# A change to a kernel

A Trainium2 kernel in raw Bass. Each change is traced through the code before it is run; then its result is given, and at the end why.

## The inputs

From the reference program:

~~~python
kernel_name = 'mk_seq_preln_d1_jaxref_r4_3ba65b'
~~~

The reference program's inputs, by name, type and shape:

~~~text
L0_attn_x: float32 [32, 512, 256]
L0_attn_Wq: float32 [256, 256]
L0_attn_bq: float32 [256]
L0_attn_Wk: float32 [256, 256]
L0_attn_bk: float32 [256]
L0_attn_Wv: float32 [256, 256]
L0_attn_bv: float32 [256]
L0_attn_Wo: float32 [256, 256]
L0_attn_bo: float32 [256]
L0_attn_W1: float32 [256, 1024]
L0_attn_b1: float32 [1024]
L0_attn_W2: float32 [1024, 256]
L0_attn_b2: float32 [256]
L0_attn_ln1_w: float32 [256]
L0_attn_ln1_b: float32 [256]
L0_attn_ln2_w: float32 [256]
L0_attn_ln2_b: float32 [256]
L0_ffn_tile_sigs: float32 [8, 32]
L0_ffn_W: float32 [8, 256, 256]
L0_ffn_b: float32 [8, 256]
~~~

## The kernel

This version passes the check below. Parts that the changes do not touch are left out, as marked.

~~~python
from contextlib import ExitStack
import math
import numpy as np
import concourse.bass as bass
from concourse import mybir
F32 = mybir.dt.float32
F32R = mybir.dt.float32r
I32 = mybir.dt.int32
U32 = mybir.dt.uint32
ALU = mybir.AluOpType
ACT = mybir.ActivationFunctionType
AX_X = mybir.AxisListType.X
P = 128
NB, L, D = 32, 512, 256
NT = L // P
KD = D // P
NH, HD = 16, 16
NPAIR = NH // 2
DFF = 1024
NM = DFF // P
NE, DPOS = 8, 32
WINDOW = 128
EPS = 1e-5
SCALE = 1.0 / math.sqrt(HD)
MASKED = -3.0e38
LOWEST = float(np.finfo(np.float32).min)
# ... lines 27 to 30 left out
DOWN_AT = (0, 0, 1, 2, 2, 4, 6, 7)
ACT_K = (4,)
SLOTS = 16
QUADS = P // SLOTS
RUN = NB // QUADS
assert RUN == NT
DEPTH = 8
AHEAD = 4
NUNIT = -(-((L + NE * (SLOTS - 1)) // SLOTS) // DEPTH) * DEPTH
NCOL = NUNIT + 2 * DEPTH
EMPTY = float(1 << 20)
# ... lines 42 to 47 stand in the diff
    parts["ident"] = np.eye(P)
    q, k = r[:, None], r[None, :]
    parts["mask"] = np.concatenate([np.where(k >= q, 0.0, MASKED), np.where(k <= q, 0.0, MASKED)], 1)
    for name, stack, part in (("sel_qh", Q_STACK, "hi"), ("sel_ql", Q_STACK, "lo"),
                              ("sel_kh", K_STACK, "hi"), ("sel_kl", K_STACK, "lo")):
        m = np.zeros((P, NPAIR // KD, P))
        for p in range(NPAIR // KD):
            for par in range(2):
                for c in range(3):
                    if stack[c] == part:
                        for d in range(HD):
                            m[2 * HD * p + HD * par + d, p, 64 * par + HD * c + d] = 1.0
        parts[name] = m.reshape(P, -1)
    kcol = np.zeros((P, 1))
    for par in range(2):
        kcol[64 * par + MAX_ROW:64 * par + MAX_ROW + 2] = -1.0
# ... lines 64 to 69 left out
    parts["first_row"] = (L * RUN * (r % QUADS))[:, None] + L * np.arange(RUN)[None, :] - 1
    parts["position_plus_1"] = r[:, None] + P * np.arange(NT)[None, :] + 1
    parts["expert_rank"] = np.broadcast_to(NE - np.arange(NE), (P, NT, NE)).reshape(P, -1)
    pos = np.arange(L, dtype=np.float32)[:, None]
# ... lines 74 to 76 left out
    code = np.zeros((L, DPOS), np.float32)
    code[:, 0::2], code[:, 1::2] = np.sin(ang), np.cos(ang)
    codeT = np.zeros((P, L))
# ... lines 80 to 84 left out
        cols += a.shape[1]
    return np.ascontiguousarray(np.concatenate(list(parts.values()), 1).astype(np.float32)), at
def build(nc, x, Wq, bq, Wk, bk, Wv, bv, Wo, bo, W1, b1, W2, b2, ln1_w, ln1_b, ln2_w, ln2_b,
          sigs, We, be, consts, at, scratch, out):
    ctx = ExitStack()
    with ctx:
        def sb(name, shape, dt=F32):
            return ctx.enter_context(nc.sbuf_tensor(name, shape, dt))
        def sem(name):
            return ctx.enter_context(nc.semaphore(name))
        score_bank = [ctx.enter_context(nc.psum_tensor(f"score_bank{i}", [P, 512], F32)) for i in range(4)]
# ... lines 96 to 102 stand in the diff
        minus_one_rows = sb("minus_one_rows", [P, 1])
        wqkv_h = sb("wqkv_h", [P, KD, 3 * D], F32R)
        wqkv_l = sb("wqkv_l", [P, KD, 3 * D], F32R)
        wo_h = sb("wo_h", [P, KD, D], F32R)
        wo_l = sb("wo_l", [P, KD, D], F32R)
        w1_h = sb("w1_h", [P, KD, DFF], F32R)
        w1_l = sb("w1_l", [P, KD, DFF], F32R)
        w2 = sb("w2", [P, NM, D])
        qkv_bias = sb("qkv_bias", [P, 6])
        b1_col = sb("b1_col", [P, NM])
        ln_col = sb("ln_col", [P, 4, KD])
        bo_row = sb("bo_row", [P, D])
        b2_row = sb("b2_row", [P, D])
        minus_half = sb("minus_half", [P, 2, NT])
        x_in = sb("x_in", [P, NT, D])
        normed = sb("normed", [P, NT, D])
        x1 = sb("x1", [P, NT, D])
        x_b2 = sb("x_b2", [P, NT, D])
        x2 = sb("x2", [P, NT, D])
        y = sb("y", [P, NT, D])
        ctxn = normed
        nT_h = sb("nT_h", [P, KD, L], F32R)
# ... lines 125 to 134 stand in the diff
        hidden = sb("hidden", [P, NM, L])
        maxT = sb("maxT", [16, L])
        row_max = sb("row_max", [P, NT, NH])
        max_parts = sb("max_parts", [P, NT, 2, 2, 2, 4])
        max_hi = sb("max_hi", [P, NT, 2, 2, 4], F32R)
        inv_sum = sb("inv_sum", [P, NT, NH])
        stats1 = sb("stats1", [P, NT, 6])
        mv1 = sb("mv1", [P, NT, 2])
        stats2 = sb("stats2", [P, NT, 6])
        mv2 = sb("mv2", [P, NT, 2])
        var1 = sb("var1", [P, 2, NT])
# ... lines 146 to 158 left out
        assert NH * VW + HD >= (NH - 1) * VW + 32
        staged = probs[:, :, :].rearrange("p a b -> p (a b)")
        stage2 = hidden[:, :, :].rearrange("p a b -> p (a b)")
        wqkv_raw = staged[:, 0:KD * 3 * D].rearrange("p (k n) -> p k n", k=KD)
        wo_raw = staged[:, 1536:1536 + KD * D].rearrange("p (k n) -> p k n", k=KD)
# ... lines 164 to 167 left out
        assert ncst <= NM * L
# ... lines 169 to 171 left out
        loaded = sem("loaded")
        dve_step = sem("dve_step")
        pool_step = sem("pool_step")
# ... lines 175 to 195 left out
        sel_ready = counted("sel_ready", 2 * NPAIR)
        qsel_done = counted("qsel_done", NPAIR)
        ksel_done = counted("ksel_done", NPAIR - len(ACT_K))
        ksel_by_act = counted("ksel_by_act", len(ACT_K))
        s_ready = counted("s_ready", NH)
        max_done = counted("max_done", NH)
# ... lines 202 to 205 left out
        sT_ready = counted("sT_ready", NPAIR * NT)
        exp_done = counted("exp_done", NPAIR * NT)
        probs_ready = counted("probs_ready", NPAIR)
        ctx_ready = counted("ctx_ready", 4)
# ... lines 210 to 216 left out
        x2_done = counted("x2_done", 2)
# ... lines 218 to 238 left out
        def until(eng, s, b, k):
            eng.wait_ge(s, b * PER[id(s)] + k)
# ... lines 241 to 252 left out
        p2_mv = sem("p2_mv")
        p2_std = sem("p2_std")
        p2_rstd = sem("p2_rstd")
        p2_scale = sem("p2_scale")
        p2_norm = sem("p2_norm")
        p2_nT = sem("p2_nT")
        p2_nTh = sem("p2_nTh")
        p2_nTl = sem("p2_nTl")
        p2_y = sem("p2_y")
        p2_scatter_rows = sem("p2_scatter_rows")
        p2_out = sem("p2_out")
# ... lines 264 to 272 stand in the diff
        BIAS_LO = 32
        all_ones = sb("all_ones", [P, P], F32R)
        rows_in = [(stage2, staged)[i // AHEAD][:, RUN * D * (i % AHEAD):RUN * D * (i % AHEAD + 1)]
                   .rearrange("p (j d) -> p j d", j=RUN) for i in range(DEPTH)]
        rows_out = [y, x2]
        unit_normed = [normed, x1]
        p2_banks = [ffn_bank, score_bank[0:2]]
        p2_T = [(nT_h, nT_l), (cn_h, cn_l)]
        b_wide = route[:, 16:16 + KD * P].rearrange("p (k n) -> p k n", k=KD)
        at_small = 16 + KD * P
        r_score, r_cand, r_onehot = (route[:, at_small + i:at_small + i + NT * NE]
                                     .rearrange("p (c e) -> p c e", e=NE) for i in (0, 32, 64))
# ... lines 285 to 301 left out
        def _(sp):
            sp.dma_start(x_in[:, :, :], x_rows[0]).then_inc(x_loaded, 16)
            sp.dma_start(cst, consts).then_inc(loaded, 16)
            sp.dma_start(wqkv_raw[:, :, 0:D], Wq.rearrange("(k p) n -> p k n", p=P)).then_inc(loaded, 16)
            sp.dma_start(wqkv_raw[:, :, D:2 * D], Wk.rearrange("(k p) n -> p k n", p=P)).then_inc(loaded, 16)
            sp.dma_start(wqkv_raw[:, :, 2 * D:], Wv.rearrange("(k p) n -> p k n", p=P)).then_inc(loaded, 16)
# ... lines 308 to 316 left out
            for row, v in ((bo_row, bo), (b2_row, b2)):
                sp.dma_start(row[:, :], v.partition_broadcast(P)).then_inc(loaded, 16)
            sp.dma_start(route[0:DPOS, 0:NE], sigs.rearrange("t p -> p t"), allow_slow_non_contiguous=True).then_inc(loaded, 16)
            sp.dma_start(ident[:, :], consts[:, at["ident"][0]:at["ident"][1]]).then_inc(loaded, 16)
            def attention(b, ahead):
                if ahead:
                    until(sp, x_used, b, 1)
                    sp.dma_start(x_in[:, :, :], x_rows[b + 1]).then_inc(x_loaded, 16)
                for half in range(2):
                    until(sp, maxT_done, b, half + 1)
                    for par in range(2):
                        for part in range(2):
# ... lines 329 to 335 stand in the diff
                until(sp, y_done, c, 2)
                sp.dma_start(y_rows[c], y[:, :, :]).then_inc(y_stored, 16)
                until(sp, y_stored, c, 16)
                sp.sem_inc(y_free, 1)
            sp.sem_inc(y_free, LEAD)
            attention(0, True)
            with sp.Fori(1, NB - 1) as b:
                attention(b, True)
                finish(b - 1)
            attention(NB - 1, False)
            finish(NB - 2)
            until(sp, ctx_ready, NB - 1, 4)
            sp.dma_start(staged[:, 0:HL].rearrange("p (e o d) -> p e o d", e=NE, o=KD),
                         We.rearrange("e (o p) d -> p e o d", p=P)).then_inc(p2_raw, 16)
            for part in (0, BIAS_LO):
                sp.dma_start(bias_raw[part:part + 1, :], be.rearrange("(a e) o -> a (e o)", a=1)).then_inc(p2_raw, 16)
            finish(NB - 1)
        @block.gpsimd
        def _(pool):
            nc.gpsimd.memset(v_ones[:, :, :], 0.0).then_inc(pool_step, 1)
# ... lines 356 to 366 stand in the diff
                apart(pool, "Pool")
                nc.gpsimd.tensor_tensor(scale1[:, :, :], var1[:, :, :], minus_half[:, :, :], ALU.pow)\
                    .then_inc(scale1_step, 1)
                if isinstance(b, int) and b < 2:
                    if b == 1:
                        until(pool, nT_ready, 0, KD)
                else:
                    until(pool, n2T_ready, b - 2, KD)
                    apart(pool, "Pool")
                until(pool, scale1_step, b, 1)
                apart(pool, "Pool")
                for t in range(NT):
                    last = nc.gpsimd.tensor_scalar(normed[:, t, :], x_in[:, t, :], minus_mean1[:, t:t + 1],
                                                   scale1[:, 1, t:t + 1], ALU.add, ALU.mult)
                last.then_inc(n1_ready, 1)
            def norm2(c):
# ... lines 383 to 388 left out
                for t in range(NT):
                    nc.gpsimd.tensor_scalar(normed[:, t, :], x2[:, t, :], minus_mean2[:, t:t + 1], scale2[:, t:t + 1],
                                            ALU.add, ALU.mult).then_inc(n2_ready, 1)
            def residual2(c):
                until(pool, n2_ready, c, NT)
                apart(pool, "Pool")
                nc.gpsimd.tensor_tensor(x2[:, :, :], x2[:, :, :], x_b2[:, :, :], ALU.add).then_inc(residual_ready, 1)
            def residuals(b):
# ... lines 397 to 399 left out
                for t in range(NT):
                    nc.gpsimd.tensor_tensor(x_b2[:, t, :], x_in[:, t, :], b2_row[:, :], ALU.add)
                for t in range(NT):
                    last = nc.gpsimd.tensor_scalar(x1[:, t, :], x_in[:, t, :], minus_mean1[:, t:t + 1],
                                                   scale1[:, 0, t:t + 1], ALU.add, ALU.mult)
                last.then_inc(x_used, 1)
                until(pool, x_used, b, 1)
                apart(pool, "Pool")
                for t in range(NT):
                    last = nc.gpsimd.tensor_tensor(x1[:, t, :], x1[:, t, :], bo_row[:, :], ALU.add)
                last.then_inc(x1_ready, 1)
            def masks(b):
# ... lines 412 to 427 stand in the diff
            norm1(1)
            masks(0)
            with pool.Fori(1, NB - 1) as b:
                norm2(b - 1)
                residual2(b - 1)
                residuals(b)
                norm1(b + 1)
                masks(b)
            norm2(NB - 2)
            residual2(NB - 2)
# ... lines 438 to 442 left out
            def gather(m, i):
                pool.wait_ge(p2_gather_rows, m + 1)
                apart(pool, "Pool")
                nc.gpsimd.indirect_dma_start(
                    rows_in[i].rearrange("p j d -> p (j d)"), None, scratch_runs,
                    bass.IndirectOffsetOnAxis(ap=gather_rows[:, i:i + 1].bitcast(U32), axis=0),
                    bounds_check=L * QUADS - 1, oob_is_err=False).then_inc(p2_gather[i], 16)
            def scatter(n, i):
# ... lines 451 to 454 left out
                for j in range(RUN):
                    nc.gpsimd.indirect_dma_start(
                        out, bass.IndirectOffsetOnAxis(ap=scatter_rows[:, i % 2, j:j + 1].bitcast(U32), axis=0),
                        rows_out[i % 2][:, j, :], None,
                        bounds_check=NB * L - 1, oob_is_err=False).then_inc(p2_scatter[i % 2], 16)
# ... lines 460 to 462 left out
            pool.wait_ge(p2_tr, NE)
# ... lines 464 to 473 left out
        def _(act):
            act.wait_ge(loaded, 16 * NLOAD)
            nc.scalar.activation(route[0:DPOS, 8:16], route[0:DPOS, 0:NE], ACT.Sign).then_inc(sign_done, 1)
            act.wait_ge(ready, 2)
            def round_banks(c, ready_sem, banks, dst, done_sem):
                for k in range(KD):
                    until(act, ready_sem, c, k + 1)
                    nc.scalar.activation(dst[:, k, :], banks[k][:, :], ACT.Copy).then_inc(done_sem, 1)
            def qk_hi(b, g):
                for i in range(2):
                    until(act, qk_ready, b, 2 * g + i + 1)
                    nc.scalar.activation(qk_h[:, i, :], ffn_bank[i][:, :], ACT.Identity,
                                         bias=qkv_bias[:, 2 * i + g:2 * i + g + 1]).then_inc(qkh_done, 1)
            def values(b):
                for u in range(2):
                    until(act, v_ready, b, u + 1)
                    dst = v_ones[:, 2 * u:2 * u + 2, 0:NH * VW].rearrange("p t (h w) -> p t h w", w=VW)[:, :, :, 1:VW]
                    nc.scalar.activation(dst, ffn_bank[u][:, :].rearrange("p (t h d) -> p t h d", t=2, d=HD),
                                         ACT.Copy).then_inc(v_done, 1)
            def stacks_out(b, pairs):
# ... lines 494 to 501 stand in the diff
                                             bias=minus_one_rows[:, 0:1]).then_inc(ksel_by_act, 1)
            def gelu(c, m):
                until(act, up_ready, c, m + 1)
                nc.scalar.activation(hidden[:, m, :], ffn_bank[m % 2][:, :], ACT.Gelu_apprx_tanh,
                                     bias=b1_col[:, m:m + 1]).then_inc(gelu_done, 1)
            def max_out(b, half):
                until(act, maxT_ready, b, half + 1)
                if half == 1:
# ... lines 510 to 522 stand in the diff
                    dst = we_h.rearrange("p e k o -> p (e k o)")[:, 512 * i:512 * i + 512]
                    nc.scalar.activation(dst, score_bank[i % 4][:, :], ACT.Copy).then_inc(p2_hi, 1)
            def iteration(b, c, ahead):
                if b is not None:
                    qk_hi(b, 0)
                    values(b)
                if c is not None:
                    round_banks(c, cT_ready, mix_bank, cn_h, cTh_done)
                if b is None:
                    weights_hi()
                if b is not None:
# ... lines 534 to 537 left out
                if b is not None:
                    stacks_out(b, range(4, NPAIR))
# ... lines 540 to 544 left out
                if b is not None:
                    for p in range(NPAIR):
# ... lines 547 to 557 left out
            def unit_norm(m, i):
# ... lines 559 to 564 left out
                for j in range(RUN):
                    last = nc.scalar.activation(unit_normed[i % 2][:, j, :], rows_in[i % DEPTH][:, j, :], ACT.Identity,
                                                bias=unit_shift[:, i % 2, j:j + 1], scale=unit_scale[:, i % 2, j:j + 1])
                last.then_inc(p2_norm, 1)
            def unit_hi(m, i):
                for k in range(KD):
                    act.wait_ge(p2_nT, m * KD + (k + 1))
                    nc.scalar.activation(p2_T[i % 2][0][:, k, :], mix_bank[k][:, :], ACT.Copy).then_inc(p2_nTh, 1)
# ... lines 573 to 580 left out
        def _(dve):
# ... lines 582 to 586 left out
            def stats(b):
# ... lines 588 to 597 left out
                nc.vector.tensor_scalar(var1[:, 0, :], mv1[:, :, 1], EPS, None, ALU.add)
                nc.vector.tensor_scalar(var1[:, 1, :], mv1[:, :, 1], 1.0 + EPS, EPS * EPS, ALU.mult, ALU.add)\
# ... lines 600 to 604 left out
            nc.vector.tensor_copy(mask[:, :], const("mask"))
# ... lines 606 to 616 left out
            link(nc.vector.tensor_tensor(qkv_bias[:, :], score_bank[0][:, 0:6], qkv_bias[:, :], ALU.add))
# ... lines 618 to 620 left out
            nc.vector.tensor_tensor(b1_col[:, :], score_bank[1][:, 0:NM], b1_col[:, :], ALU.add)
            def spread(a):
                return a.unsqueeze(2).broadcast_to([P, NT, NE])
            rank3 = const("expert_rank").rearrange("p (c e) -> p c e", e=NE)
            link(nc.vector.tensor_copy(r_score, score_bank[3][:, 0:NT * NE].rearrange("p (c e) -> p c e", e=NE)))
# ... lines 626 to 631 left out
            nc.vector.tensor_tensor(bo_row[:, :], score_bank[2][:, 0:D], bo_row[:, :], ALU.add)
            nc.vector.tensor_copy(r_score, score_bank[0][:, 0:NT * NE].rearrange("p (c e) -> p c e", e=NE))
            link(nc.vector.tensor_scalar(r_int[:, 0:NE], score_bank[1][:, 0:NE], float(SLOTS - 1), None, ALU.add))
            link(nc.vector.tensor_scalar(r_int[:, 0:NE], r_int[:, 0:NE], SLOTS.bit_length() - 1, None,
                                         ALU.arith_shift_right))
            nc.vector.tensor_copy(r_groups, r_int[:, 0:NE])
            link(nc.vector.memset(r_start, 0.0))
            for e in range(NE - 1):
                link(nc.vector.tensor_tensor(r_start[:, e + 1:e + 2], r_start[:, e:e + 1], r_groups[:, e:e + 1],
                                             ALU.add))
            link(nc.vector.memset(r_gexp, 0.0))
            for e in range(1, NE):
                link(nc.vector.scalar_tensor_tensor(r_gexp, const("unit_iota"), r_start[:, e:e + 1], r_gexp,
                                                    ALU.is_ge, ALU.add))
            nc.vector.tensor_copy(unit_expert[:, :], r_gexp)
            link(nc.vector.tensor_scalar(r_start, r_start, float(SLOTS), None, ALU.mult))
            link(nc.vector.tensor_tensor(r_score, r_score, r_start.unsqueeze(1).broadcast_to([P, NT, NE]), ALU.add))
            link(nc.vector.tensor_tensor(r_score, r_score, r_onehot, ALU.mult))
            link(nc.vector.tensor_reduce(r_small[:, 0, :], r_score, AX_X, ALU.add))
# ... lines 651 to 654 left out
            link(nc.vector.scalar_tensor_tensor(r_small[:, 2, :], r_small[:, 1, :], -float(SLOTS), r_small[:, 0, :],
                                                ALU.mult, ALU.add))
# ... lines 657 to 663 left out
            nc.vector.tensor_scalar(r_gexp, score_bank[2][:, 0:NCOL], 0.0, EMPTY, ALU.is_equal, ALU.mult)
            link(nc.vector.tensor_scalar(r_tmp, score_bank[2][:, 0:NCOL], float(QUADS), const("first_run"),
                                         ALU.mult, ALU.add))
            link(nc.vector.tensor_tensor(row_index[:, :, 0], r_gexp, r_tmp, ALU.add))
            for j in range(RUN):
                link(nc.vector.scalar_tensor_tensor(row_index[:, :, 1 + j], score_bank[2][:, 0:NCOL],
                                                    const("first_row")[:, j:j + 1], r_gexp, ALU.add, ALU.add))
            nc.vector.memset(max_parts[:, :, :, :, :, :], 0.0).then_inc(ready, 1)
            dve.wait_ge(ready, 2)
            def rest_of_bank(c, k, banks, hi, hi_done, lo, lo_done):
                until(dve, hi_done, c, k + 1)
                nc.vector.tensor_tensor(lo[:, k, :], banks[k][:, :], hi[:, k, :].bitcast(F32), ALU.subtract)\
                    .then_inc(lo_done, 1)
            def rest_of_banks(c, banks, hi, hi_done, lo, lo_done):
                for k in range(KD):
                    rest_of_bank(c, k, banks, hi, hi_done, lo, lo_done)
            def normalise(c):
                for t in range(NT):
                    until(dve, ctxq_ready, c, t + 1)
                    heads = score_bank[t][:, :].rearrange("p (h w) -> p h w", w=32)
                    nc.vector.reciprocal(inv_sum[:, t, :].unsqueeze(2), heads[:, :, 0:1]).then_inc(inv_step, 1)
                for t in range(NT):
                    heads = score_bank[t][:, :].rearrange("p (h w) -> p h w", w=32)
                    until(dve, inv_step, c, t + 1)
                    nc.vector.tensor_tensor(ctxn[:, t, :].rearrange("p (h d) -> p h d", d=HD), heads[:, :, 1:VW],
                                            inv_sum[:, t, :].unsqueeze(2).broadcast_to([P, NH, HD]), ALU.mult)\
                        .then_inc(ctxn_done, 1)
            def qk_lo(b, g, i):
                until(dve, qkh_done, b, 2 * g + i + 1)
                nc.vector.scalar_tensor_tensor(qk_l[:, i, :], ffn_bank[i][:, :],
                                               qkv_bias[:, 2 * i + g:2 * i + g + 1],
                                               qk_h[:, i, :].bitcast(F32), ALU.add, ALU.subtract)\
                    .then_inc(qkl_done, 1)
            def after_attention(c, u):
                until(dve, x1_ready, c, 1)
                until(dve, attn_ready, c, u + 1)
                nc.vector.tensor_tensor(x2[:, 2 * u:2 * u + 2, :].rearrange("p t d -> p (t d)"),
                                        score_bank[2 + u][:, :],
                                        x1[:, 2 * u:2 * u + 2, :].rearrange("p t d -> p (t d)"), ALU.add)\
                    .then_inc(x2_done, 1)
                until(dve, x2_done, c, u + 1)
                for t in range(2 * u, 2 * u + 2):
                    nc.vector.bn_stats(stats2[:, t, :], x2[:, t, :]).then_inc(bn2_step, 1)
            def aggregate2(c):
                for t in range(NT):
                    until(dve, bn2_step, c, t + 1)
                    apart(dve, "DVE")
                    last = nc.vector.bn_aggr(mv2[:, t, :], stats2[:, t, :])
                last.then_inc(aggr2_step, 1)
                until(dve, aggr2_step, c, 1)
                nc.vector.tensor_scalar(minus_mean2[:, :], mv2[:, :, 0], -1.0, None, ALU.mult)
                nc.vector.tensor_scalar(var2[:, :], mv2[:, :, 1], EPS, None, ALU.add).then_inc(mv2_ready, 1)
            def k_stack_of(b, p):
                if p in ACT_K:
                    return
# ... lines 719 to 735 stand in the diff
                src = row_max[:, :, 8 * half:8 * half + 8].rearrange("p t (j a) -> p t a j", a=2)
                for par in range(2):
                    nc.vector.tensor_copy(max_hi[:, :, half, par, :], src[:, :, par, :]).then_inc(maxhi_step, 1)
                for par in range(2):
                    until(dve, maxhi_step, b, 2 * half + par + 1)
                    hi = max_hi[:, :, half, par, :].bitcast(F32)
                    nc.vector.tensor_copy(max_parts[:, :, half, par, 0, :], hi)
                    last = nc.vector.tensor_tensor(max_parts[:, :, half, par, 1, :], src[:, :, par, :], hi,
                                                   ALU.subtract)
                last.then_inc(parts_done, 1)
            def outputs(c, u):
# ... lines 747 to 750 left out
                nc.vector.tensor_tensor(y[:, 2 * u:2 * u + 2, :].rearrange("p t d -> p (t d)"),
                                        ffn_bank[u][:, :],
                                        x2[:, 2 * u:2 * u + 2, :].rearrange("p t d -> p (t d)"), ALU.add)\
                    .then_inc(y_done, 1)
            def save_ctx(b, g):
                until(dve, ctx_ready, b, g + 1)
                nc.vector.tensor_copy(ctxT[:, g, :], mix_bank[g % 2][:, :]).then_inc(ctx_saved, 1)
            def weights_lo():
                dve.wait_ge(p2_raw, 48)
                dve.wait_ge(p2_zeroed, 1)
                for part in (0, BIAS_LO):
                    nc.vector.tensor_copy(bias_parts[part:part + 1, :], bias_raw[part:part + 1, :]).then_inc(p2_bias, 1)
                dve.wait_ge(p2_bias, 2)
                lo_row = slice(BIAS_LO, BIAS_LO + 1)
                nc.vector.tensor_tensor(bias_parts[lo_row, :], bias_raw[lo_row, :], bias_parts[lo_row, :].bitcast(F32),
                                        ALU.subtract)
                for i in range(NE):
                    dve.wait_ge(p2_hi, i + 1)
                    part = slice(KD * D * i, KD * D * i + KD * D)
                    nc.vector.tensor_tensor(we_l.rearrange("p e k o -> p (e k o)")[:, part], score_bank[i % 4][:, :],
                                            we_h.rearrange("p e k o -> p (e k o)")[:, part].bitcast(F32),
                                            ALU.subtract).then_inc(p2_weights, 1)
            def iteration(b, c, ahead):
# ... lines 774 to 781 left out
                    k_stack_of(b, 0)
                    k_stack_of(b, 1)
                if c is not None:
                    after_attention(c, 0)
                if b is not None:
                    k_stack_of(b, 2)
                if c is not None:
                    after_attention(c, 1)
                    aggregate2(c)
                if b is not None:
                    k_stack_of(b, 3)
# ... lines 793 to 803 stand in the diff
                    if c is not None:
                        rest_of_bank(c, k, mix_bank, cn_h, n2Th_done, cn_l, n2Tl_done)
                if b is not None:
# ... lines 807 to 813 stand in the diff
                            stats(b + 1)
                    max_split(b, 1)
                if c is not None:
                    outputs(c, 0)
                if b is not None:
                    save_ctx(b, 0)
                    save_ctx(b, 1)
                if c is not None:
                    outputs(c, 1)
                if b is not None:
                    save_ctx(b, 2)
# ... lines 825 to 845 left out
            def scale_shift(m, i):
# ... lines 847 to 849 left out
                scale, shift = unit_scale[:, i % 2, :], unit_shift[:, i % 2, :]
                nc.vector.reciprocal(scale, unit_std[:, i % 2, :]).then_inc(p2_rstd, 1)
                dve.wait_ge(p2_rstd, m + 1)
                nc.vector.scalar_tensor_tensor(shift, mv2[:, :, 0], -1.0, scale, ALU.mult, ALU.mult)\
# ... lines 854 to 859 left out
            def unit_out(n, i, n0):
# ... lines 861 to 864 left out
                for u in range(2):
                    dve.wait_ge(p2_y, 2 * n + (u + 1))
                    nc.vector.tensor_tensor(
                        rows_out[i % 2][:, 2 * u:2 * u + 2, :].rearrange("p t d -> p (t d)"),
                        p2_banks[i % 2][u][:, :],
                        rows_in[i % DEPTH][:, 2 * u:2 * u + 2, :].rearrange("p t d -> p (t d)"), ALU.add)\
# ... lines 871 to 888 left out
        def _(pe):
            mm = nc.tensor.matmul
            pe.wait_ge(loaded, 16 * NLOAD)
            for m in range(6):
                for k in range(KD):
                    mm(score_bank[0][:, m:m + 1], wqkv_raw[:, k, P * m:P * m + P], ln_col[:, 1, k:k + 1],
                       start=k == 0, stop=k == KD - 1)
            for m in range(NM):
                for k in range(KD):
                    mm(score_bank[1][:, m:m + 1], w1_raw[:, k, P * m:P * m + P], ln_col[:, 3, k:k + 1],
                       start=k == 0, stop=k == KD - 1)
            pe.wait_ge(sign_done, 1)
            for c in range(NT):
                last = mm(score_bank[3][:, NE * c:NE * c + NE], const("position_code")[0:DPOS, P * c:P * c + P],
                   route[0:DPOS, NE:2 * NE], start=True, stop=True)
            last.then_inc(setup_mm, 1)
            pe.wait_ge(setup_dve, 1)
            for k in range(KD):
                last = mm(score_bank[2][:, 0:D], b_wide[:, k, :], wo_raw[:, k, :],
# ... lines 908 to 910 left out
            for c in range(NT):
                for c2 in range(c + 1):
                    mm(score_bank[0][:, NE * c:NE * c + NE], const("before") if c2 == c else const("ones"),
                       r_onehot[:, c2, :], start=c2 == 0, stop=c2 == c)
            for c in range(NT):
                last = mm(score_bank[1][:, 0:NE], const("ones"), r_onehot[:, c, :], start=c == 0, stop=c == NT - 1)
            last.then_inc(setup_mm, 1)
            pe.wait_ge(setup_dve, 3)
            for c in range(NT):
                last = mm(score_bank[2][:, 0:NCOL], r_row[:, c, :], r_group[:, c, :], start=c == 0, stop=c == NT - 1)
            last.then_inc(setup_mm, 1)
            pe.wait_ge(ready, 2)
            def split_product(out, pairs):
                terms = [(a[0], a[2]) for a in pairs] + [(a[1], a[2]) for a in pairs] + [(a[0], a[3]) for a in pairs]
                for i, (lhsT, rhs) in enumerate(terms):
                    last = mm(out, lhsT, rhs, start=i == 0, stop=i == len(terms) - 1)
# ... lines 927 to 933 left out
            def input_transposes(b):
                if not (isinstance(b, int) and b == 0):
                    until(pe, exp_done, b - 1, NT * (NPAIR - 1) + 2)
                until(pe, n1_ready, b, 1)
                transpose_rows(normed, input_bank, nT_ready)
            def context_to_rows(c):
                until(pe, ctx_saved, c, 4)
                for t in range(NT):
                    for g in range(4):
                        last = nc.tensor.transpose(score_bank[t][:, P * g:P * g + P], ctxT[:, g, P * t:P * t + P],
                                                   ident[:, :])
                    last.then_inc(ctxq_ready, 1)
            def until_stacks(b, i, n):
                by_act = sum(p < n for p in ACT_K)
                if i == 0:
                    until(pe, qsel_done, b, n)
                else:
                    until(pe, ksel_done, b, n - by_act)
                    if by_act:
                        until(pe, ksel_by_act, b, by_act)
            def project_qk(b, g):
# ... lines 955 to 957 left out
                for i in range(2):
                    if g == 1:
                        until_stacks(b, i, 4)
                    w = slice(D * i + P * g, D * i + P * g + P)
                    split_product(ffn_bank[i][:, :], [
# ... lines 963 to 972 left out
            def project_v(b):
                for u in range(2):
                    until(pe, qkl_done, b, u + 1)
                    for s in range(2):
                        c = slice(P * (2 * u + s), P * (2 * u + s) + P)
                        last = split_product(ffn_bank[u][:, D * s:D * s + D], [
                            (nT_h[:, k, c], nT_l[:, k, c], wqkv_h[:, k, 2 * D:], wqkv_l[:, k, 2 * D:])
                            for k in range(KD)])
                    last.then_inc(v_ready, 1)
            def project_out(c, u):
                until(pe, cTl_done, c, KD)
                for s in range(2):
                    cols = slice(P * (2 * u + s), P * (2 * u + s) + P)
                    last = split_product(score_bank[2 + u][:, D * s:D * s + D], [
                        (cn_h[:, k, cols], cn_l[:, k, cols], wo_h[:, k, :], wo_l[:, k, :]) for k in range(KD)])
                last.then_inc(attn_ready, 1)
            def stacks(b, p):
                if p % 4 == 0:
                    until(pe, qkl_done, b, p // 2 + 2)
                elif p == 1:
                    until(pe, v_done, b, 2)
                elif p == 5:
                    until(pe, max_done, b, 2)
                for i in range(2):
                    if p % 4 >= 2:
                        until_stacks(b, i, p - 1)
                    bank = select_bank[p // 4][(2 * p + i) % 4]
                    h, l = (("sel_qh", "sel_ql"), ("sel_kh", "sel_kl"))[i]
# ... lines 1001 to 1022 stand in the diff
                    until(pe, n2_ready, c, t + 1)
                    for k in range(KD):
                        last = nc.tensor.transpose(mix_bank[k][:, P * t:P * t + P], normed[:, t, P * k:P * k + P],
                                                   ident[:, :])
                        if t == NT - 1:
                            last.then_inc(n2T_ready, 1)
            def up(c, m, b):
                if m == 0:
                    until(pe, n2Tl_done, c, KD)
                    if b is not None:
                        until_stacks(b, 0, NPAIR - 1)
                        until_stacks(b, 1, NPAIR - 1)
                elif m >= 2:
                    until(pe, gelu_done, c, m - 1)
                w = slice(P * m, P * m + P)
                split_product(ffn_bank[m % 2][:, :], [
                    (w1_h[:, k, w], w1_l[:, k, w], cn_h[:, k, :], cn_l[:, k, :]) for k in range(KD)
                ]).then_inc(up_ready, 1)
            def max_transposes(b, half):
                until(pe, parts_done, b, half + 1)
                for t in range(NT):
                    last = nc.tensor.transpose(
                        mix_bank[half][0:16, P * t:P * t + P],
                        max_parts[:, t, half, :, :, :].rearrange("p a b c -> p (a b c)"), ident[:, :])
                last.then_inc(maxT_ready, 1)
            def down(c, t, part):
                if t == 0 and part == 0:
                    until(pe, gelu_done, c, NM)
                for m in range(NM // 4 * part, NM // 4 * (part + 1)):
                    last = mm(ffn_bank[t // 2][:, D * (t % 2):D * (t % 2) + D], hidden[:, m, P * t:P * t + P],
                              w2[:, m, :], start=m == 0, stop=m == NM - 1)
                if t % 2 and part == 3:
                    last.then_inc(down_ready, 1)
# ... lines 1056 to 1071 stand in the diff
                    until(pe, maxT_done, b, g + 1)
                else:
                    until(pe, ctx_saved, b, g - 1)
                for kc in range(NT):
# ... lines 1076 to 1082 stand in the diff
                                  skip_group_check=True)
                last.then_inc(ctx_ready, 1)
            def weights():
                pe.wait_ge(p2_raw, 48)
                for e in range(NE):
                    if e == 2:
                        until(pe, x2_done, NB - 1, 2)
                    if e >= 4:
                        pe.wait_ge(p2_weights, e - 3)
                    for k in range(KD):
                        for o in range(KD):
                            last = nc.tensor.transpose(score_bank[e % 4][:, D * k + P * o:D * k + P * o + P],
                                                       we_raw[:, e, o, P * k:P * k + P], ident[:, :])
                    last.then_inc(p2_tr, 1)
            def iteration(b, c, ahead):
# ... lines 1098 to 1115 left out
                if b is not None:
                    scores(b, 0, c)
                    scores(b, 1, c)
                    project_qk(b, 1)
                    scores(b, 2, c)
                if c is not None:
                    n2_transposes(c)
                if b is not None:
                    for p in range(4, NPAIR):
                        stacks(b, p)
                for m in range(NM):
                    if c is not None:
                        up(c, m, b)
                    if b is not None:
                        scores(b, 3 + m, c)
                    if b is not None and m == MAX_AT:
                        max_transposes(b, 0)
                for t in range(2):
                    for part in range(4):
                        if b is not None and (t, part) in SCORES_AT:
                            scores(b, 11 + SCORES_AT.index((t, part)), c)
                        if c is not None:
                            down(c, t, part)
                if b is not None:
                    for p in range(NPAIR):
# ... lines 1141 to 1151 left out
                elif c is not None:
# ... lines 1153 to 1165 left out
            def unit_products(n, i):
                pe.wait_ge(p2_nTl, n * KD + KD)
                hi, lo = p2_T[i % 2]
                e = pe.value_load(unit_expert[0:1, bass.ds(n, 1)], min_val=0, max_val=NE - 1)
                for j in range(RUN):
                    dst = p2_banks[i % 2][j // 2][:, D * (j % 2):D * (j % 2) + D]
                    c = slice(P * j, P * j + P)
                    terms = [(a[:, k, c], w[:, bass.ds(e, 1), k, :]) for a, w in ((hi, we_h), (lo, we_h), (hi, we_l))
                             for k in range(KD)]
                    terms.append((all_ones[:, :], bias_of[:, bass.ds(e, 1), :]))
                    for t, (lhsT, rhs) in enumerate(terms):
                        last = mm(dst, lhsT, rhs, start=t == 0, stop=t == len(terms) - 1)
                    if j % 2:
                        last.then_inc(p2_y, 1)
            pe.wait_ge(p2_weights, NE)
# ... lines 1181 to 1189 left out
def kernel(**inputs):
# ... lines 1191 to 1201 left out
    scratch = nc.dram_tensor("attended", (L, NB * D), F32, kind="Internal").ap()
    out = nc.dram_tensor("out_rows", (NB * L, D), F32, kind="ExternalOutput").ap()
    build(nc, *args, cst, at, scratch, out)
    r = run_bass_kernel_spmd(nc, [arrays], core_ids=[0])
    return r.results[0]["out_rows"].reshape(NB, L, D)
~~~

## The check

Each version is built for the chip and then run in the instruction-level simulator with its race detector on. The run must end, and the outputs must be finite and agree with the reference within bounds. A version can fail by a data race, a semaphore race, a deadlock, NaN or inf, wrong values, a read of memory that it has not written, or a refusal by the build. The simulator fills memory that was never written with NaN and refuses most reads of bytes that still belong to an earlier tile.

## Change 1, to the kernel above

~~~diff
--- before.py
+++ after.py
@@ -42,6 +42,8 @@
 Q_STACK = ("hi", "lo", "hi")
 K_STACK = ("hi", "hi", "lo")
 MAX_ROW = 3 * HD
+HALF = P // 2
+HEAD = 8 * P
 def shape_constants():
     r = np.arange(P)
     parts = {}
@@ -96,7 +98,7 @@
         ffn_bank = [ctx.enter_context(nc.psum_tensor(f"ffn_bank{i}", [P, 512], F32)) for i in range(2)]
         mix_bank = [ctx.enter_context(nc.psum_tensor(f"mix_bank{i}", [P, 512], F32)) for i in range(2)]
         input_bank = score_bank[0:2]
-        select_bank = [score_bank[0:2] + ffn_bank, ffn_bank + score_bank[2:4]]
+        select_bank = [score_bank[0:2] + ffn_bank, ffn_bank + [score_bank[1], score_bank[3]]]
         ident = sb("ident", [P, P])
         mask = sb("mask", [P, 2 * P])
         sel = {n: sb(n, [P, NPAIR // KD, P], F32R) for n in ("sel_qh", "sel_ql", "sel_kh", "sel_kl")}
@@ -125,10 +127,11 @@
         nT_l = sb("nT_l", [P, KD, L], F32R)
         qk_h = sb("qk_h", [P, 2, L], F32R)
         qk_l = sb("qk_l", [P, 2, L], F32R)
-        q_pad = sb("q_pad", [P, NPAIR, 2, L], F32R)
+        q_stack = sb("q_stack", [P, NPAIR, L], F32R)
         k_stack = sb("k_stack", [P, NPAIR, L], F32R)
         v_ones = sb("v_ones", [P, NT, NH * VW + HD])
-        probs = sb("probs", [P, 4, 7 * 2 * P])
+        probs = sb("probs", [P, 4, 2 * HEAD])
+        we_rest = sb("we_rest", [P, NE * KD * D], F32R)
         ctxT = sb("ctxT", [P, 4, L])
         cn_h = sb("cn_h", [P, KD, L], F32R)
         cn_l = sb("cn_l", [P, KD, L], F32R)
@@ -264,9 +267,8 @@
         p2_scatter = [sem(f"p2_scatter{i}") for i in range(2)]
         HL = NE * KD * D
         we_raw = staged[:, 0:HL].rearrange("p (e o d) -> p e o d", e=NE, o=KD)
-        pads = q_pad[:, :, :, :].rearrange("p a b c -> p (a b c)")
-        we_h = pads[:, 0:HL].rearrange("p (e k o) -> p e k o", e=NE, k=KD)
-        we_l = pads[:, HL:2 * HL].rearrange("p (e k o) -> p e k o", e=NE, k=KD)
+        we_h = q_stack[:, :, :].rearrange("p a b -> p (a b)").rearrange("p (e k o) -> p e k o", e=NE, k=KD)
+        we_l = we_rest[:, :].rearrange("p (e k o) -> p e k o", e=NE, k=KD)
         bias_parts = k_stack[:, :, :].rearrange("p a b -> p (a b)")[:, 0:NE * D]
         bias_of = bias_parts.rearrange("p (e o) -> p e o", e=NE)
         bias_raw = staged[:, HL:HL + NE * D]
@@ -329,7 +331,7 @@
                             row = 64 * par + MAX_ROW + part
                             src = 8 * par + 4 * part
                             sp.dma_start(
-                                q_pad[row:row + 1, 4 * half:4 * half + 4, par, :].bitcast(F32),
+                                q_stack[row:row + 1, 4 * half:4 * half + 4, :].bitcast(F32),
                                 maxT[src:src + 4, :],
                             ).then_inc(max_rows[half], 16)
             def finish(c):
@@ -356,11 +358,11 @@
             nc.gpsimd.memset(minus_half[:, :, :], -0.5).then_inc(pool_step, 1)
             nc.gpsimd.memset(eps_col[:, :], EPS).then_inc(pool_step, 1)
             nc.gpsimd.memset(all_ones[:, :].bitcast(F32), 1.0).then_inc(pool_step, 1)
-            nc.gpsimd.memset(q_pad[:, :, :, :].bitcast(F32), 0.0).then_inc(pool_step, 1)
             pool.wait_ge(pool_step, 1)
             nc.gpsimd.memset(v_ones[:, :, 0:NH * VW].rearrange("p t (h w) -> p t h w", w=VW)[:, :, :, 0:1],
                              1.0).then_inc(pool_step, 1)
-            pool.wait_ge(pool_step, 6)
+            pool.wait_ge(pool_step, 5)
+            nc.gpsimd.memset(probs[:, :, HEAD - P:HEAD], 0.0).then_inc(pool_step, 1)
             nc.gpsimd.memset(scale2[:, :], 0.0).then_inc(ready, 1)
             def norm1(b):
                 until(pool, mv1_ready, b, 1)
@@ -412,16 +414,15 @@
                 for p in range(NPAIR):
                     until(pool, exp_done, b, NT * (p + 1))
                     apart(pool, "Pool")
-                    blocks = probs[:, p % 4, 0:12 * P].rearrange("p (a h q) -> p a h q", h=2, q=P)
-                    same, after = blocks[:, :, 0, :], blocks[:, :, 1, :]
-                    last = probs[:, p % 4, 12 * P:14 * P].rearrange("p (a q) -> p a q", q=P)
-                    for part, n, sign in ((same, 6, 1), (last, 2, 1), (after, 6, -1)):
+                    blocks = probs[:, p % 4, :].rearrange("p (a h q) -> p a h q", h=2, q=P)
+                    same, after = blocks[:, :, 0, :], blocks[:, 0:7, 1, :]
+                    for part, n, sign in ((same, 8, 1), (after, 7, -1)):
                         done = nc.gpsimd.affine_select(
                             out=part, in_=part, compare_op=ALU.is_ge, fill=0.0,
                             base=0 if sign == 1 else WINDOW - P, pattern=[[0, n], [sign, P]],
                             channel_multiplier=-sign)
                     done.then_inc(probs_ready, 1)
-            pool.wait_ge(pool_step, 6)
+            pool.wait_ge(pool_step, 5)
             norm1(0)
             pool.wait_ge(ready, 2)
             residuals(0)
@@ -494,8 +495,7 @@
                 for p in pairs:
                     until(act, sel_ready, b, 2 * p + 1)
                     bank = select_bank[p // 4][(2 * p) % 4]
-                    nc.scalar.activation(q_pad[0:64, p, 0, :], bank[0:64, :], ACT.Copy)
-                    nc.scalar.activation(q_pad[64:P, p, 1, :], bank[64:P, :], ACT.Copy).then_inc(qsel_done, 1)
+                    nc.scalar.activation(q_stack[:, p, :], bank[:, :], ACT.Copy).then_inc(qsel_done, 1)
                     if p in ACT_K:
                         until(act, sel_ready, b, 2 * p + 2)
                         nc.scalar.activation(k_stack[:, p, :], select_bank[p // 4][(2 * p + 1) % 4][:, :], ACT.Identity,
@@ -510,13 +510,15 @@
                     until(act, max_rows[0], b, 64)
                 nc.scalar.activation(maxT[:, :], mix_bank[half][0:16, :], ACT.Copy).then_inc(maxT_done, 1)
             def exps(b, p):
-                for kc in range(NT):
-                    until(act, sT_ready, b, NT * p + kc + 1)
-                    if kc == 0 and p >= 4 and p % 2 == 0:
-                        until(act, ctx_ready, b, p // 2 - 1)
-                    n = 4 * P if kc < NT - 1 else 2 * P
-                    nc.scalar.activation(probs[:, p % 4, 4 * P * kc:4 * P * kc + n], score_bank[kc][:, 0:n],
-                                         ACT.Exp, scale=SCALE).then_inc(exp_done, 1)
+                for u in range(2):
+                    n = 4 * P if u == 0 else 3 * P
+                    for par in range(2):
+                        until(act, sT_ready, b, NT * p + 2 * u + par + 1)
+                        if u == 0 and par == 0 and p >= 4 and p % 2 == 0:
+                            until(act, ctx_ready, b, p // 2 - 1)
+                        at_head = HEAD * par + 4 * P * u
+                        nc.scalar.activation(probs[:, p % 4, at_head:at_head + n], score_bank[2 * u + par][:, 0:n],
+                                             ACT.Exp, scale=SCALE).then_inc(exp_done, 1)
             def weights_hi():
                 for i in range(NE):
                     act.wait_ge(p2_tr, i + 1)
@@ -719,17 +721,20 @@
                 until(dve, sel_ready, b, 2 * p + 2)
                 nc.vector.tensor_scalar(k_stack[:, p, :], select_bank[p // 4][(2 * p + 1) % 4][:, :],
                                         minus_one_rows[:, 0:1], None, ALU.add).then_inc(ksel_done, 1)
-            def head_max(b, h):
-                until(dve, s_ready, b, h + 1)
+            def unit_max(b, n):
+                until(dve, s_ready, b, n + 1)
                 apart(dve, "DVE")
-                for t in range(NT):
-                    bank = score_bank[2 * (h % 2) + t // 2]
-                    c0 = 2 * P * (t % 2)
-                    lo = P if t == 0 else 0
-                    block_ = bank[:, c0 + lo:c0 + 2 * P]
-                    last = nc.vector.tensor_tensor_reduce(
-                        out=block_, in0=block_, in1=mask[:, lo:2 * P],
-                        scale=1.0, scalar=LOWEST, op0=ALU.add, op1=ALU.max, accum_out=row_max[:, t, h:h + 1])
+                p, u = n // 2, n % 2
+                for par in range(2):
+                    for t in range(2 * u, 2 * u + 2):
+                        bank = score_bank[u + 2 * par]
+                        c0 = 2 * P * (t % 2)
+                        lo = P if t == 0 else 0
+                        block_ = bank[:, c0 + lo:c0 + 2 * P]
+                        h = 2 * p + par
+                        last = nc.vector.tensor_tensor_reduce(
+                            out=block_, in0=block_, in1=mask[:, lo:2 * P],
+                            scale=1.0, scalar=LOWEST, op0=ALU.add, op1=ALU.max, accum_out=row_max[:, t, h:h + 1])
                 last.then_inc(max_done, 1)
             def max_split(b, half):
                 until(dve, max_done, b, 8 * half + 8)
@@ -793,11 +798,11 @@
                 else:
                     weights_lo()
                 if b is not None:
-                    head_max(b, 0)
+                    unit_max(b, 0)
                     qk_lo(b, 1, 0)
                     qk_lo(b, 1, 1)
-                    head_max(b, 1)
-                    head_max(b, 2)
+                    unit_max(b, 1)
+                    unit_max(b, 2)
                 for k in range(KD):
                     if b is not None:
                         k_stack_of(b, 4 + k)
@@ -807,7 +812,7 @@
                     for p in range(4 + KD, NPAIR):
                         k_stack_of(b, p)
                     for h in range(3, NH):
-                        head_max(b, h)
+                        unit_max(b, h)
                         if h == 7:
                             max_split(b, 0)
                         if h == STATS_AT and ahead:
@@ -1001,22 +1006,23 @@
                     mm(bank[:, :], sel[h][:, p % 4, :], qk_h[:, i, :], start=True, stop=False)
                     mm(bank[:, :], sel[l][:, p % 4, :], qk_l[:, i, :], start=False, stop=True)\
                         .then_inc(sel_ready, 1)
-            def scores(b, h, c):
-                if h == 0 or h == 3:
-                    until_stacks(b, 0, NPAIR if h else 3)
-                    until_stacks(b, 1, NPAIR if h else 3)
-                if h == 1:
+            def scores(b, n, c):
+                if n == 0 or n == 3:
+                    until_stacks(b, 0, NPAIR if n else 3)
+                    until_stacks(b, 1, NPAIR if n else 3)
+                if n < 2:
                     if c is not None:
-                        until(pe, x2_done, c, 2)
-                elif h >= 2:
-                    until(pe, max_done, b, h - 1)
-                p = h // 2
-                for t in range(NT):
-                    bank = score_bank[2 * (h % 2) + t // 2]
+                        until(pe, x2_done, c, n + 1)
+                else:
+                    until(pe, max_done, b, n - 1)
+                p, u = n // 2, n % 2
+                for t in range(2 * u, 2 * u + 2):
                     c0 = 2 * P * (t % 2)
                     lo = P if t == 0 else 0
-                    last = mm(bank[:, c0 + lo:c0 + 2 * P], q_pad[:, p, h % 2, P * t:P * t + P],
-                              k_stack[:, p, P * (t - 1) + lo:P * (t + 1)], start=True, stop=True)
+                    for par in range(2):
+                        rows = slice(HALF * par, HALF * par + HALF)
+                        last = mm(score_bank[u + 2 * par][:, c0 + lo:c0 + 2 * P], q_stack[rows, p, P * t:P * t + P],
+                                  k_stack[rows, p, P * (t - 1) + lo:P * (t + 1)], start=True, stop=True)
                 last.then_inc(s_ready, 1)
             def n2_transposes(c):
                 for t in range(NT):
@@ -1056,16 +1062,22 @@
             def scores_T(b, p):
                 if p % 4 == 0:
                     until(pe, max_rows[p // 4], b, 64)
-                for kc in range(NT):
+                for u in range(2):
                     if p == 0:
-                        until(pe, max_done, b, NH - 1 + kc // 2)
+                        until(pe, max_done, b, NH)
                     else:
-                        until(pe, exp_done, b, NT * (p - 1) + kc + 1)
-                    q1 = min(P * (kc + 2), L)
-                    n = q1 - P * kc
-                    mm(score_bank[kc][:, 0:2 * n].rearrange("p (h q) -> p h q", h=2),
-                       k_stack[:, p, P * kc:P * kc + P], q_pad[:, p, :, P * kc:q1],
-                       start=True, stop=True).then_inc(sT_ready, 1)
+                        until(pe, exp_done, b, NT * (p - 1) + 2 * u + 2)
+                    for kc in range(2 * u, 2 * u + 2):
+                        q1 = min(P * (kc + 2), L)
+                        n = q1 - P * kc
+                        c0 = 2 * P * (kc % 2)
+                        for par in range(2):
+                            rows = slice(HALF * par, HALF * par + HALF)
+                            done = mm(score_bank[2 * u + par][:, c0:c0 + n],
+                                      k_stack[rows, p, P * kc:P * kc + P], q_stack[rows, p, P * kc:q1],
+                                      start=True, stop=True)
+                            if kc % 2:
+                                done.then_inc(sT_ready, 1)
             def context(b, g):
                 until(pe, probs_ready, b, 2 * g + 2)
                 if g < 2:
@@ -1076,7 +1088,7 @@
                     n = 2 * P if kc < NT - 1 else P
                     for j in range(4):
                         slot = 2 * (g % 2) + j // 2
-                        r0 = 4 * P * kc + n * (j % 2)
+                        r0 = HEAD * (j % 2) + 2 * P * kc
                         last = mm(mix_bank[g % 2][32 * j:32 * j + 32, P * kc:P * kc + n],
                                   v_ones[:, kc, VW * (4 * g + j):VW * (4 * g + j) + 32],
                                   probs[:, slot, r0:r0 + n], start=kc == 0, stop=kc == NT - 1,
~~~

### Trace

**1. The hunks in order.**
- Constants `HALF = 64`, `HEAD = 1024`.
- `select_bank[1]`: score banks 2, 3 become 1, 3.
- `q_pad [P,8,2,512]` becomes `q_stack [P,8,512]`; `probs` slots grow from 1792 to 2048 columns; `we_rest [P,4096]` is new.
- `we_h` views `q_stack`, `we_l` views `we_rest`.
- The row-max DMA targets `q_stack`.
- Pool setup: the `q_pad` memset goes, a memset of `probs[:, :, HEAD - P:HEAD]` comes, and waits of 6 become 5.
- `masks`: two selects over 8 and 7 blocks.
- ACT: one query copy per pair; `exps` loops over `u`, `par`.
- DVE: `head_max` becomes `unit_max`, with a unit being a pair and a half of the row tiles.
- PE: `scores` and `scores_T` use 64-row operands; `context` takes a new `r0`.

**2. Select banks.** Pairs 4 and 6 use ffn banks; pairs 5 and 7 use score banks 1 and 3. Does pair 5 overwrite live scores? Unit 0 fills banks 0, 2; unit 1 fills 1, 3; unit 2 fills 0, 2. `elif p == 5: until(pe, max_done, b, 2)` waits for the maxima of units 0 and 1, so banks 1 and 3 are free. Unit 2 may still be live, but in banks 0 and 2. Unit 3 returns to 1 and 3 behind `until_stacks(b, 0, NPAIR if n else 3)`. This closes.

**3. Sizes and aliases.** `q_stack` has 8·512 = 4096 columns and HL is 8·2·256 = 4096, so `we_h` fits exactly; `we_rest` also has 4096. q_pad's 32 KiB equals `q_stack` plus `we_rest`; `probs` adds 4 KiB per partition. Allocations stand in omitted lines, so the total cannot be formed.

**4. Are q rows 48 to 63 defined without the old zero memset?** The copy `q_stack[:, p, :]` takes all 128 rows. `sel_qh`/`sel_ql` set only columns `64 * par + HD * c + d`, up to 47 in each half, so the matmul gives zeros in rows 48 to 63. The first scores therefore multiply the -1 key rows by zero. Every row is written before it is read.

**5. Row-max DMA against scores.** Half 0 overwrites rows 48, 49, 112, 113 of pairs 0 to 3. `max_split(b, 0)` waits for `max_done` 8, which covers units 0 to 7, that is pairs 0 to 3 and both halves. Their matmuls have ended, and `maxT_done` follows. `row_max` for heads 0 to 7 is complete, because unit (p, u) writes heads 2p, 2p+1 for t = 2u, 2u+1.

**6. Scores counts.** Sixteen units match `s_ready` and `max_done` of NH = 16. Unit 0 writes bank 2 after `x2_done` 1, and bank 2 is what `after_attention(c, 0)` reads; unit 1 writes bank 3 after 2. Unit n ≥ 2 reuses the banks of n-2 and waits for `max_done` n-1. The last, unit 15, waits for 14.

**7. Row tiles sharing a bank.** The Trainium skill's PSUM page says that different row tiles must not access one bank at the same time. In `scores`, par 0 writes bank u and par 1 bank u+2; in `scores_T` they write 2u and 2u+1. No pair of concurrent row tiles shares a bank. The change of roles between the two phases is behind `until(pe, max_done, b, NH)`, whose maxima need all score matmuls. Operands match at partitions 0:64 and 64:128.

**8. scores_T to exps.** For u = 0 each bank gets kc 0 at columns 0:256 and kc 1 at 256:512. For u = 1, kc 2 fills 0:256 and kc 3 fills 256:384, so `3 * P` reads only written columns. The increment falls on odd kc, par 0 then par 1: four per pair, in the order that `NT * p + 2 * u + par + 1` expects. Pair 1, u = 0 waits for exp 2; u = 1 waits for 4. Pair 7 waits for 26 and 28. The counts close.

**9. Layout of probs.** Head 0 occupies 0:896 and head 1 1024:1920. `context` reads `HEAD * (j % 2) + 2 * P * kc`, ending at 768:896 and 1792:1920. The `after` select covers blocks a = 0 to 6; a = 3 is 896:1024, which no exp writes. That gap needs initialising, and the new memset is its source. The `same` select covers a = 0 to 7 at offset 0, all written by exps.

**10. What else lives in the gap at setup?** The passing code keeps `staged = probs[:, :, :].rearrange("p a b -> p (a b)")`, with `wqkv_raw = staged[:, 0:KD * 3 * D]`, columns 0 to 1535. For k = 1 the weights start at 768, and their Wq part is 768:1024. Slot 0's gap, 896:1024, is thus the second 128 columns of Wq, k = 1. Slot 1's gap starts at 2944; what is staged there is in an omitted line.

**11. Is the memset ordered against the load?** SP issues `sp.dma_start(wqkv_raw[:, :, 0:D], Wq...)` as its third instruction, with no wait printed before it; completion raises `loaded`. The Pool block begins with the `v_ones` memset. Hunk and listing are contiguous there: minus_half, eps_col, all_ones, `wait_ge(pool_step, 1)`, the ones in `v_ones`, `wait_ge(pool_step, 5)`, then the probs memset. Those five increments all come from Pool itself. Nothing waits on `loaded`, nor does SP wait on `pool_step`. The DMA's write and the memset's write of slot 0, 896:1024 are unordered.

**12. Readers of those bytes.** PE waits `loaded` and then reads `wqkv_raw[:, k, P * m:P * m + P]`; k = 1, m = 1 is exactly 896:1024. Its only printed wait is on `loaded`, so the memset also races with this read. Should the memset land after the DMA, part of Wq is zero and the query bias comes out wrong. Should it land first, the gap holds finite Wq values that no context matmul reads. `ready` comes only after the memset, too late for this early read.

**13. Remaining Pool wait.** `pool.wait_ge(pool_step, 5)` before `norm1(0)` no longer covers the probs memset, which is increment 6. `masks(0)` comes much later; the definition of `apart` is in omitted lines. This is secondary.

**14. Weighing.** The half-array matmuls, counts and layout hold. The new memset of `probs` covers staged Wq with neither side waiting for the other, on every schedule and in the first instructions of the run. Wrong values are a possible consequence on some timings, but the unordered pair exists on all of them. The forecast is a data race between the Pool memset and the Wq load, or PE's read of it.

Verdict before the run: it fails with a data race (chance of passing: 5 in 100).

### Result

The version failed with a data race.

~~~text
RaceCondition: Single-core race (core 0)
WRITE(probs) without proper synchronization with prior op WRITE(probs) that updates loaded to 32, but this WRITE only waited on loaded >= 0. The prior op is SDMA packets on HWDGE queue of SP (qSPDynamicHW) engines 0,1,2,3,4,5,6,7,8,9,10,11,12,13,14,15 (#2 on engine 0).
Prior Instruction I-54 :  SP DMACopy out=[dt.float32@probs_set:[[8192, 128], [768, 2], [1, 256]]] in=[dt.float32@in_L0_attn_Wq_set:[[256, 128], [32768, 2], [1, 256]]] queue=qSPDynamicHW mode=Copy oob_is_err=True cce_op=AluOpType.bypass single_packet=False ant_dge_precooked=True  update:S[loaded]+=16
Current Instruction I-165 :  PL Memset wait:S[pool_step]>=5 out=[dt.float32@probs_set+896:[[8192, 128], [2048, 4], [1, 128]]] mode=Const constant=0  update:S[pool_step]++1
~~~

## Trying a fix

Step 11 found this: I-54, SP's Wq load, raises `loaded` to 32, while Pool's memset I-165 at +896 waited only for `pool_step` 5. The memset needs the load and every setup reader behind it; `ready` 2, rather than `loaded` alone, also covers step 12's PE read.

~~~diff
--- before.py
+++ after.py
@@ -363,5 +363,4 @@
                              1.0).then_inc(pool_step, 1)
             pool.wait_ge(pool_step, 5)
-            nc.gpsimd.memset(probs[:, :, HEAD - P:HEAD], 0.0).then_inc(pool_step, 1)
             nc.gpsimd.memset(scale2[:, :], 0.0).then_inc(ready, 1)
             def norm1(b):
@@ -426,4 +425,6 @@
             norm1(0)
             pool.wait_ge(ready, 2)
+            nc.gpsimd.memset(probs[:, :, HEAD - P:HEAD], 0.0).then_inc(pool_step, 1)
+            pool.wait_ge(pool_step, 6)
             residuals(0)
             norm1(1)
~~~

Likely all staged weights are read before DVE raises `ready`, so the moved memset follows both load and readers. `exps` never writes the gap. The sixth `pool_step` increment comes after the wait for 5, and the new wait for 6 settles the zeros before `masks(0)`, closing step 13 too. The remaining risks are a left-out reader of staged data beyond `ready`, a left-out wait on `pool_step`, or a later fault in the half-array products. Chance of passing: 83 in 100.

The patched version passed the check.

The run confirms that the moved memset clears the check's data race; the patched version was not run on a chip. The patch cures the fault, giving up only the clearing of the gap ahead of `norm1(0)`. The cause states that `ready` 2 covers the PE read, but DVE's waits on the setup products, and the lines that fill `wqkv_h` and `wqkv_l`, are left out, so that part is a guess which the run bears out. No run tested `pool.wait_ge(pool_step, 6)` alone.

## Why change 1 failed

The deciding rule is in the message: an engine's write over bytes that an earlier SP DMA writes must be ordered after that DMA's completion, by a wait on its semaphore or through other waits. A staging view makes a load and a clearing of padding write the same bytes.

Before the change, Pool's setup memsets did not touch `probs`. Pool reached it first in `masks`, after `exp_done`, and ACT's `exps` wrote it only after waiting for `loaded` and for `ready` 2.

A chip can be harmed. The failing code orders neither side, so a memset landing after the load zeroes 128 columns of Wq at k = 1 (not run).

The trace in hindsight. The forecast was right. Step 11 decided it, with step 10 supplying the columns, and the message names the same pair.

A recount agrees with slot 1's gap at 2944, the five Pool increments, pair 7's waits of 26 and 28, and unit 15's wait of 14.

The run stopped at the two writes, so it did not show step 12's second race, with PE's read at k = 1, m = 1. In the patched version the memset stands behind `ready` 2. In the patched version the wait for the sixth `pool_step` increment covers the memset before `masks(0)`.

Steps 3, 10 and 13 left points to omitted lines. The patched version settles that space sufficed and that the half-array matmuls and counts pass the simulator; it settles nothing about a chip.

To carry over. When an added write touches a buffer that also serves as staging for loads, compute its columns against every staged view, and find what orders it against the load and against the readers of the staged data, whether a wait on the load's own semaphore or a chain such as the one through `ready`.
